# A change to a kernel

A Trainium2 kernel in raw Bass. Each change is traced through the code before it is run; then its result is given, and at the end why.

## The inputs

The reference program's inputs, by name, type and shape:

~~~text
x: float32 [16, 64, 256]
ctx_1024: float32 [16, 1601, 256]
L0_xattn_Wq: float32 [256, 256]
L0_xattn_bq: float32 [256]
L0_xattn_Wk: float32 [256, 256]
L0_xattn_bk: float32 [256]
L0_xattn_Wv: float32 [256, 256]
L0_xattn_bv: float32 [256]
L0_xattn_Wo: float32 [256, 256]
L0_xattn_bo: float32 [256]
L0_attn_weight_q: float32 [256, 256]
L0_attn_weight_k: float32 [256, 256]
L0_attn_weight_v: float32 [256, 256]
L0_attn_theta: float32 [256]
L0_ffn_in_proj_w: float32 [768, 256]
L0_ffn_in_proj_b: float32 [768]
L0_ffn_out_proj_w: float32 [256, 256]
L0_ffn_out_proj_b: float32 [256]
L0_ffn_ln1_g: float32 [256]
L0_ffn_ln1_b: float32 [256]
L0_ffn_ln2_g: float32 [256]
L0_ffn_ln2_b: float32 [256]
L0_ffn_wg: float32 [256, 8]
L0_ffn_w1: float32 [8, 256, 1024]
L0_ffn_b1: float32 [8, 1024]
L0_ffn_w2: float32 [8, 1024, 256]
L0_ffn_b2: float32 [8, 256]
L1_xattn_norm_w: float32 [256]
L1_xattn_norm_b: float32 [256]
L1_xattn_norm1_w: float32 [256]
L1_xattn_norm1_b: float32 [256]
L1_xattn_Wq: float32 [256, 256]
L1_xattn_bq: float32 [256]
L1_xattn_Wk: float32 [256, 256]
L1_xattn_bk: float32 [256]
L1_xattn_Wv: float32 [256, 256]
L1_xattn_bv: float32 [256]
L1_xattn_Wo: float32 [256, 256]
L1_xattn_bo: float32 [256]
L1_attn_input_weights: float32 [256, 256]
L1_attn_xis: float32 [256]
L1_attn_proj_matrix: float32 [256, 256]
L1_ffn_q_node_w: float32 [15, 256]
L1_ffn_q_node_b: float32 [15]
L1_ffn_q_w1: float32 [16, 256, 64]
L1_ffn_q_b1: float32 [16, 64]
L1_ffn_q_w2: float32 [16, 64, 256]
L1_ffn_q_b2: float32 [16, 256]
L1_ffn_k_node_w: float32 [15, 256]
L1_ffn_k_node_b: float32 [15]
L1_ffn_k_w1: float32 [16, 256, 64]
L1_ffn_k_b1: float32 [16, 64]
L1_ffn_k_w2: float32 [16, 64, 256]
L1_ffn_k_b2: float32 [16, 256]
L1_ffn_v_node_w: float32 [15, 256]
L1_ffn_v_node_b: float32 [15]
L1_ffn_v_w1: float32 [16, 256, 64]
L1_ffn_v_b1: float32 [16, 64]
L1_ffn_v_w2: float32 [16, 64, 256]
L1_ffn_v_b2: float32 [16, 256]
~~~

## The kernel

This version passes the check below. Parts that the changes do not touch are left out, as marked.

~~~python
from contextlib import ExitStack
import concourse.bass as bass
import numpy as np
# ... lines 4 to 9 stand in the diff
B, L, D = 16, 64, 256
S = 1601
P = 128
N = B * L
NT = N // P
KD = D // P
NC = -(-S // P)
SL = S - (NC - 1) * P
SW = -(-S // 4)
QUARTERS = [(i * SW, min(SW, S - i * SW)) for i in range(4)]
# ... lines 20 to 26 left out
H1, HD1 = 16, 16
NLEAF, NNODE, DEPTH, TREES = 16, 15, 4, 3
HALF = N // 2
# ... lines 30 to 58 left out
class Core:
    def __init__(self, nc, ctx):
        self.nc, self.sig = nc, None
        self.psum = ctx.enter_context(nc.psum_tensor("psum", [P, 8, 512], F32))
        self.params, self.packs = {}, {}
    def tensor(self, ctx, name, shape, dt=F32):
        return ctx.enter_context(self.nc.sbuf_tensor(name, shape, dt))
    def phase(self, build, *args):
        self.sig = Signals(self.nc)
        build(self, *args)
        self.sig.close()
    def load_pack(self, ctx, pack):
        tile = self.tensor(ctx, pack, [P, WIDTH[pack]])
        self.packs[pack] = tile
        at = 0
# ... lines 74 to 77 left out
    def p(self, name):
        return self.params[name]
    def w(self, name):
        return self.params[name].rearrange("p (k n) -> p k n", k=KD)
def natural(dram):
    return dram.rearrange("(t b) l d -> (b l) t d", t=NT)
def norm_vector(dve, sig, tag, scratch, src, dst, ready=(), gain=None, shift=None):
    stats, moments, var, std, rstd = scratch
    for s, v in ready:
        dve.wait_ge(s, v)
    for t in range(NT):
        dve.bn_stats(stats[:, t, :], src[:, t, :]).then_inc(sig(f"{tag}_stats"), 1)
    for t in range(NT):
        dve.wait_ge(sig(f"{tag}_stats"), t + 1)
        dve.bn_aggr(moments[:, t, :], stats[:, t, :]).then_inc(sig(f"{tag}_moments"), 1)
    dve.wait_ge(sig(f"{tag}_moments"), NT)
    dve.tensor_scalar(var[:, :], moments[:, :, 1], EPS, None, ALU.add).then_inc(sig(f"{tag}_var"), 1)
    dve.wait_ge(sig(f"{tag}_std"), 1)
    dve.reciprocal(rstd[:, :], std[:, :]).then_inc(sig(f"{tag}_rstd"), 1)
    dve.wait_ge(sig(f"{tag}_rstd"), 1)
    for t in range(NT):
        dve.tensor_scalar(dst[:, t, :], src[:, t, :], moments[:, t, 0:1], rstd[:, t:t + 1],
                          ALU.subtract, ALU.mult).then_inc(sig(f"{tag}_out"), 1)
    if gain is not None:
        dve.wait_ge(sig(f"{tag}_out"), NT)
        for t in range(NT):
            dve.tensor_tensor(dst[:, t, :], dst[:, t, :], gain, ALU.mult).then_inc(sig(f"{tag}_gained"), 1)
        for t in range(NT):
            dve.wait_ge(sig(f"{tag}_gained"), t + 1)
            dve.tensor_tensor(dst[:, t, :], dst[:, t, :], shift, ALU.add).then_inc(sig(f"{tag}_shifted"), 1)
# ... lines 108 to 110 left out
def turn_tensor(pe, core, tag, src, first, ready, free=()):
    for s, v in free:
        pe.wait_ge(s, v)
    for c in range(2):
        for s, each in ready:
            pe.wait_ge(s, 4 * (c + 1) if each else 1)
        for k in range(KD):
            for j in range(4):
                last = pe.transpose(core.psum[:, first + 2 * c + k, j * P:(j + 1) * P],
                                    src[:, 4 * c + j, k * P:(k + 1) * P], core.p("ident"))
            last.then_inc(core.sig(f"{tag}_ps"), 1)
# ... lines 122 to 125 left out
def turn_scalar(act, core, tag, dst, first, group=False):
    for c in range(2):
        act.wait_ge(core.sig(f"{tag}_ps"), 2 * c + 1)
        out, bank = dst[:, 0, c * HALF:(c + 1) * HALF], core.psum[:, first + 2 * c, :]
        if group:
            out, bank = by_group(dst, 0, c), grouped(bank)
        act.activation(out, bank, ACT.Copy).then_inc(core.sig(f"{tag}_a"), 1)
def turn_vector(dve, core, tag, dst, first, group=False):
    for c in range(2):
        dve.wait_ge(core.sig(f"{tag}_ps"), 2 * c + 2)
        out, bank = dst[:, 1, c * HALF:(c + 1) * HALF], core.psum[:, first + 2 * c + 1, :]
        if group:
            out, bank = by_group(dst, 1, c), grouped(bank)
        dve.tensor_copy(out, bank).then_inc(core.sig(f"{tag}_d"), 1)
def project_tensor(pe, core, tag, weight, src, first, src_tag, free=(), ready=()):
# ... lines 141 to 150 left out
def project_scalar(act, core, tag, dst, first, bias=None, scale=1.0):
    for c in range(2):
        act.wait_ge(core.sig(f"{tag}_ps"), 2 * c + 1)
        b = 0.0 if bias is None else bias[:, 0:1]
        act.activation(dst[:, 0, c * HALF:(c + 1) * HALF], core.psum[:, first + 2 * c, :],
                       ACT.Identity, bias=b, scale=scale).then_inc(core.sig(f"{tag}_a"), 1)
def project_vector(dve, core, tag, dst, first, bias, op=ALU.add):
    for c in range(2):
        dve.wait_ge(core.sig(f"{tag}_ps"), 2 * c + 2)
        dve.tensor_scalar(dst[:, 1, c * HALF:(c + 1) * HALF], core.psum[:, first + 2 * c + 1, :],
                          bias[:, 1:2], None, op).then_inc(core.sig(f"{tag}_d"), 1)
def both(sig, tag, v=2):
    return [(sig(f"{tag}_a"), v), (sig(f"{tag}_d"), v)]
def rows_tensor(pe, core, tag, src, weight, first, waits):
# ... lines 165 to 179 left out
def phase_topk_read(core, x, drams, cstats):
    nc, sig, ps = core.nc, core.sig, core.psum
    with ExitStack() as ctx:
# ... lines 183 to 200 left out
        fence = core.tensor(ctx, "a_fence", [P, 1])
# ... lines 202 to 205 left out
        T_BANK, V_BANK = 4, 6
        @block.sync
        def _(sp):
            sp.dma_start(x[:, :, :], natural(drams["x"])).then_inc(sig("a_x_in"), 16)
            sp.dma_start(core.packs["pk"][:, :], drams["pk"]).then_inc(sig("ident_in"), 16)
            sp.dma_start(params[:, :], drams["pa"]).then_inc(sig("a_params_in"), 16)
            def load(i, u, turn):
                for j in range(2):
                    at = bass.ds(4 * i + 2 * u + j, 1)
                    if turn is not None:
                        sp.wait_ge(sig("a_scores_ps"), 8 * i + 4 * u - 4)
                    sp.dma_start(cT[:, u, j, :, :], ctxT[at].rearrange("b (k p) s -> p (b k) s", p=P))\
                      .then_inc(sig(f"a_cT_in{u}{j}"), 16)
                for j in range(2):
                    at = bass.ds(4 * i + 2 * u + j, 1)
                    if turn is not None:
                        sp.wait_ge(sig("a_pair_read"), 2 * i + u - 1)
                        sp.wait_ge(sig("a_pair_stats"), 2 * i + u - 1)
# ... lines 224 to 299 left out
        def _(act):
# ... lines 301 to 306 left out
            def gather(i, u, first=False):
# ... lines 308 to 311 left out
                for c, (s0, w) in enumerate(QUARTERS):
                    act.wait_ge(sig("a_scores_ps"), 4 * n + c + 1)
                    act.activation(scores[:, u, s0:s0 + w], ps[:, c, 0:w], ACT.Identity,
                                   bias=pair_c[:, u:u + 1], scale=D ** -0.5).then_inc(sig("a_scores"), 1)
# ... lines 316 to 323 left out
            def take(i, u, first=False):
# ... lines 325 to 337 left out
                act.activation(read[:, bass.ds(2 * i + u, 1), :].rearrange("p a d -> p (a d)"),
                               ps[:, V_BANK, 0:D], ACT.Copy, scale=inv[:, u:u + 1]).then_inc(sig("a_read"), 1)
# ... lines 340 to 355 left out
        def _(dve):
# ... lines 357 to 367 left out
            def pair_inputs(i, u):
                t = 2 * i + u
                dve.tensor_copy(pair_c[:, u:u + 1], qbk[:, bass.ds(t, 1)]).then_inc(sig("a_pair_c"), 1)
                dve.wait_ge(sig("a_pair_c"), t + 1)
                dve.tensor_copy(pair_q[:, u, :, :], keyqT[:, :, bass.ds(t * P, P)]).then_inc(sig("a_pair_q"), 1)
            def choose(i, u, first=False):
                n = 2 * i + u
                dve.wait_ge(sig("a_scores"), 4 * n + 4)
                for r in range(TOPK // 8):
                    src = scores[:, u, :] if r == 0 else left[:, :]
# ... lines 378 to 380 left out
                    dve.max(best[:, r, :], src).then_inc(sig("a_best"), 1)
# ... lines 382 to 386 left out
                    dve.match_replace(left[:, :], best[:, r, :], src, LOWEST).then_inc(sig("a_left"), 1)
# ... lines 388 to 425 left out
def phase_retention(core, x, drams):
    nc, sig, ps = core.nc, core.sig, core.psum
    with ExitStack() as ctx:
# ... lines 429 to 439 left out
        def _(sp):
            sp.dma_start(params[:, :], drams["pb0"]).then_inc(sig("b_params_in"), 16)
# ... lines 442 to 464 left out
        def _(act):
# ... lines 466 to 472 left out
            for i in range(NT // 2):
                act.wait_ge(sig("b_v_ps"), i + 1)
                act.activation(v[:, 2 * i:2 * i + 2, :], two(ps[:, 4 + i, :]), ACT.Copy).then_inc(sig("b_v"), 1)
        @block.vector
        def _(dve):
# ... lines 478 to 483 left out
            for i in range(2):
                dve.wait_ge(sig("b_sT_ps"), i + 1)
                dve.tensor_tensor(sT[:, 4 * i:4 * i + 4, :], ps[:, i, :].rearrange("p (t n) -> p t n", t=4), decay,
                                  ALU.mult).then_inc(sig("b_sT"), 1)
# ... lines 488 to 503 left out
def phase_mha(core, x, y1, w1, w2, drams):
    nc, sig, ps = core.nc, core.sig, core.psum
    G, J = 8, 8
    with ExitStack() as ctx:
# ... lines 508 to 520 left out
        probT = core.tensor(ctx, "m_probT", [P, 2, H0, P])
# ... lines 522 to 528 left out
        def _(sp):
            sp.dma_start(params[:, :], drams["pb1"]).then_inc(sig("m_params_in"), 16)
# ... lines 531 to 582 left out
        def _(act):
# ... lines 584 to 592 left out
            for g in range(G):
# ... lines 594 to 596 left out
                act.activation(probT[:, g % 2, :, :], ps[:, 4 + g % 2, :], ACT.Copy).then_inc(sig("m_probT"), 1)
                act.wait_ge(sig("m_oT_ps"), g + 1)
                act.activation(group(oT, g)[:, 0, :, :], ps[:, 6 + g % 2, 0:P].rearrange("p (l j) -> p l j", j=J),
                               ACT.Copy).then_inc(sig("m_oT_a"), 1)
            norm_scalar(act, sig, "m_ln2", scratch2)
        @block.vector
        def _(dve):
# ... lines 604 to 612 left out
            mask = core.p("mha_mask").unsqueeze(1).broadcast_to([P, 2, 2 * P])
            def masked(g):
                u = g % 2
                dve.wait_ge(sig("m_s_ps"), g + 1)
                dve.scalar_tensor_tensor(s[:, u, :, :].rearrange("p (r m) n -> p r (m n)", r=2),
                                         ps[:, 2 * u:2 * u + 2, 0:2 * P],
                                         HD0 ** -0.5, mask, ALU.mult, ALU.add).then_inc(sig("m_s"), 1)
# ... lines 620 to 661 left out
def phase_experts(core, x, y1, w1, w2, drams):
    nc, sig, ps = core.nc, core.sig, core.psum
    with ExitStack() as ctx:
# ... lines 665 to 682 left out
        def _(sp):
            sp.dma_start(params[:, :], drams["pc"]).then_inc(sig("c_params_in"), 16)
            with sp.Fori(1, E // 2) as i:
                for u in range(2):
                    sp.wait_ge(sig("c_y_ps"), 2 * i + u - 1)
# ... lines 688 to 773 left out
        def _(dve):
# ... lines 775 to 790 left out
            dve.tensor_tensor(tmp[:, :, :], logit[:, :, :], wide(col[:, 2, :]), ALU.subtract).then_inc(sig("c_less"), 1)
# ... lines 792 to 814 left out
            def hidden(i, u, first=False):
# ... lines 816 to 818 left out
                for q in range(2):
                    dve.wait_ge(sig("c_hT_ps"), 2 * n + q + 1)
                    bias = b1[:, bass.ds(n, 1), 4 * q:4 * q + 4].rearrange("p a f -> p (a f)")
                    dve.tensor_tensor(hT[:, u, 4 * q:4 * q + 4, :], ps[:, q, :].rearrange("p (f n) -> p f n", f=4),
                                      bias.unsqueeze(2).broadcast_to([P, 4, CAP]), ALU.add).then_inc(sig("c_hT"), 1)
            def output(i, u):
                n = 2 * i + u
                dve.wait_ge(sig("c_y_ps"), n + 1)
                at = bass.ds(n, 1)
                dve.tensor_tensor(y[:, at, :].rearrange("p a d -> p (a d)"), ps[:, 2 + u, 0:D],
                                  b2[:, at, :].rearrange("p a d -> p (a d)"), ALU.add).then_inc(sig("c_y"), 1)
# ... lines 830 to 838 left out
            for t in range(NT):
                dve.wait_ge(sig("c_back_ps"), t // 2 + 1)
                dve.scalar_tensor_tensor(y2[:, t, :], ps[:, 4 + t // 2, (t % 2) * D:(t % 2 + 1) * D], gate[:, t:t + 1],
                                         y1[:, t, :], ALU.mult, ALU.add).then_inc(sig("c_y2"), 1)
            norm_vector(dve, sig, "c_ln", scratch, y2, y2, [(sig("c_y2"), NT)], core.p("ln2_g"), core.p("ln2_b"))
            for t in range(NT):
                dve.wait_ge(sig("c_ln_shifted"), t + 1)
                dve.tensor_tensor(x[:, t, :], x[:, t, :], y2[:, t, :], ALU.add).then_inc(sig("c_x"), 1)
# ... lines 847 to 856 stand in the diff
        mean = core.tensor(ctx, "d_mean", [P, B * NC])
        rstd = core.tensor(ctx, "d_rstd", [P, B * NC])
        diff = core.tensor(ctx, "d_diff", [P, B * NC])
        wk = core.tensor(ctx, "d_wk", [P, KD, D])
        wv = core.tensor(ctx, "d_wv", [P, KD, D])
# ... lines 862 to 874 stand in the diff
        negmax = core.tensor(ctx, "d_negmax", [P, 2])
        sums = core.tensor(ctx, "d_sums", [P, 2, 4, 4])
        total = core.tensor(ctx, "d_total", [P, 4])
        inv = core.tensor(ctx, "d_inv", [P, 4])
        invw = core.tensor(ctx, "d_invw", [P, P])
# ... lines 880 to 889 stand in the diff
        outT = OT
        block = ctx.enter_context(nc.Block())
        def mixed_pair(f):
            return mixed[:, :, 2 * f:2 * f + 2, :].rearrange("p h r d -> p r h d")
        def bank_pair(f):
            return ps[0:B * QL, f, :].rearrange("p (r h d) -> p r h d", r=2, h=H1)
# ... lines 896 to 903 left out
        def wait(eng, name, value):
            if not (isinstance(value, int) and value <= 0):
                eng.wait_ge(sig(name), value)
        @block.sync
        def _(sp):
            sp.dma_start(params[:, :], drams["pd"]).then_inc(sig("d_params_in"), 16)
            def load(b, u):
                sp.dma_start(rowsN[:, u, :, :], drams["ctx_rows"][bass.ds(b, 1)].rearrange("b (c p) d -> p (b c) d", p=P))\
                  .then_inc(sig(f"d_rows_in{u}"), 16)
            load(0, 0)
            load(1, 1)
# ... lines 915 to 921 stand in the diff
            for q in range(QL):
                sp.dma_start(drams["mixed"].rearrange("b (h q) d -> q b h d", q=QL)[q],
# ... lines 924 to 937 stand in the diff
                last.then_inc(sig("d_moments"), 1)
                pool.wait_ge(sig("d_moments"), b + 1)
                pool.tensor_tensor(fence[:, 1:2], mean[:, 0:1], mean[:, 0:1], ALU.add)
                for c in range(NC):
                    pool.tensor_scalar(rowsN[:, u, c, :], rowsN[:, u, c, :], moments[:, u, 0, c:c + 1],
                                       moments[:, u, 1, c:c + 1], ALU.subtract, ALU.mult).then_inc(sig("d_normed"), 1)
            def spread_queries(i, u, first=False):
                b = 2 * i + u
# ... lines 946 to 962 stand in the diff
                for u in range(2):
                    normalise(i, u)
                    spread_queries(i, u)
        @block.tensor
        def _(pe):
            pe.wait_ge(sig("d_params_in"), 16)
            for w, col in (("l1_wk", 0), ("l1_wv", 2)):
                for m in range(KD):
                    for k in range(KD):
# ... lines 972 to 999 stand in the diff
                                             wv[:, k, :], start=(k == 0), stop=(k == KD - 1))
                last.then_inc(sig("d_fill_ps"), 1)
# ... lines 1002 to 1030 stand in the diff
                    for g in range(4):
                        f = m * P + 32 * g
                        last = pe.matmul(ps[32 * g:32 * g + 32, V_BANK, m * P:(m + 1) * P], val[0:w, u, c, f:f + 32],
                                         probT[0:w, g, c, :], start=(c == 0), stop=(c == NC - 1),
                                         tile_position=(0, 32 * g))
                last.then_inc(sig("d_weigh_ps"), 1)
                wait(pe, "d_invw", quad + 1)
                pe.matmul(ps[:, V_BANK, 2 * P + m * P:3 * P + m * P], invw[:, :], core.p("ident"), start=True,
                          stop=True).then_inc(sig("d_invT_ps"), 1)
            def batch(i, u, fills=True):
                nxt = (i, 1) if u == 0 else (i + 1, 0)
                for p in range(PAIRS):
                    if p + 1 < PAIRS:
                        score(i, u, p + 1)
                    elif fills:
                        score(*nxt, 0)
                    these = list(SLOT_FILLS[p]) if fills else []
                    for t in range(4):
                        turn(i, u, p, t)
# ... lines 1050 to 1056 stand in the diff
                fill(0, 0, n)
            turn_tensor(pe, core, "d_natT", nat, 0, [(sig("d_ln1_shifted"), True)])
            project_tensor(pe, core, "d_QT", core.w("l1_wq"), natT, 0, "d_natT", ready=both(sig, "d_natT"))
            for s, n in both(sig, "d_QT"):
                pe.wait_ge(s, n)
            score(0, 0, 0)
            batches(pe, batch, lambda: batch(B // 2 - 1, 1, fills=False))
            pe.wait_ge(sig("d_out"), 2)
            for r in range(HD1):
                for m in range(KD):
                    last = pe.transpose(ps[0:B * QL, r // 2, (r % 2) * D + m * P:(r % 2) * D + (m + 1) * P],
# ... lines 1068 to 1074 stand in the diff
            act.wait_ge(sig("d_rowvar"), 1)
            act.activation(diff[:, :], rstd[:, :], ACT.Sqrt).then_inc(sig("d_rowstd"), 1)
            norm_scalar(act, sig, "d_ln0", scratch)
# ... lines 1078 to 1103 stand in the diff
                act.activation(exps[:, p % 2, s0:s0 + w], ps[:, c, 0:w], ACT.Exp, bias=negmax[:, p % 2:p % 2 + 1],
                               accum_out=sums[:, p // 4, p % 4, c:c + 1]).then_inc(sig("d_exps"), 1)
            def batch(i, u, fills=True):
                nxt = (i, 1) if u == 0 else (i + 1, 0)
                for p in range(PAIRS):
                    these = list(SLOT_FILLS[p]) if fills else []
                    for t in range(4):
                        if p + 1 < PAIRS:
                            exp(i, u, p + 1, t)
                        elif fills:
                            exp(*nxt, 0, t)
# ... lines 1115 to 1121 stand in the diff
            project_scalar(act, core, "d_QT", QT, 0, core.p("l1_bq"))
            for c in range(4):
                exp(0, 0, 0, c)
            batches(act, batch, lambda: batch(B // 2 - 1, 1, fills=False))
            for f in range(0, HD1 // 2, 2):
                act.wait_ge(sig("d_mixed_ps"), f + 1)
                act.activation(mixed_pair(f), bank_pair(f), ACT.Copy).then_inc(sig("d_mixed_a"), 1)
# ... lines 1129 to 1131 left out
        def _(dve):
# ... lines 1133 to 1149 left out
            for dst, w in ((wk, "l1_wk"), (wv, "l1_wv")):
                for k in range(KD):
                    dve.tensor_scalar(dst[:, k, :], core.w(w)[:, k, :], core.p("n_wcol")[:, k:k + 1], None, ALU.mult)\
                       .then_inc(sig("d_weights"), 1)
            dve.wait_ge(sig("d_shift_ps"), 1)
            dve.tensor_tensor(bk[:, :], ps[:, V_BANK, 0:2], core.p("l1_bk"), ALU.add).then_inc(sig("d_shift"), 1)
            dve.tensor_tensor(bv[:, :], ps[:, V_BANK, 2:4], core.p("l1_bv"), ALU.add).then_inc(sig("d_shift"), 1)
# ... lines 1157 to 1167 stand in the diff
                wait(dve, "d_exps", 4 * (n - 1))
                dve.tensor_reduce(negmax[:, p % 2:p % 2 + 1], top[:, p % 2, :], X, ALU.max, negate=True)\
                   .then_inc(sig("d_negmax"), 1)
            def take_turn(i, u, p, t):
                n = PAIRS * (2 * i + u) + p
                if t == 0 and p % 4 == 0:
                    wait(dve, "d_weigh_ps", 2 * (2 * i + u) + p // 4)
                wait(dve, "d_probT_ps", 4 * n + t + 1)
# ... lines 1176 to 1184 stand in the diff
                dve.tensor_reduce(total[:, :], sums[:, m, :, :], X, ALU.add).then_inc(sig("d_total"), 1)
                wait(dve, "d_total", quad + 1)
                dve.reciprocal(inv[:, :], total[:, :]).then_inc(sig("d_inv"), 1)
                wait(dve, "d_inv", quad + 1)
                dve.tensor_copy(invw[:, :].rearrange("p (g n) -> p g n", g=4),
                                inv[:, :].unsqueeze(2).broadcast_to([P, 4, 32])).then_inc(sig("d_invw"), 1)
            def take_heads(i, u, m):
                b = 2 * i + u
                quad = 2 * b + m
                wait(dve, "d_invT_ps", quad + 1)
                dve.tensor_copy(invT[:, :], ps[:, V_BANK, 2 * P + m * P:3 * P + m * P]).then_inc(sig("d_invT"), 1)
                wait(dve, "d_invT", quad + 1)
                dve.tensor_tensor(on[:, :], ps[:, V_BANK, m * P:(m + 1) * P], invT[:, :], ALU.mult)\
                   .then_inc(sig("d_weighed"), 1)
                wait(dve, "d_weighed", quad + 1)
                dve.tensor_scalar(even[:, :], on[:, 0:L], core.p("parity")[:, 0:1], None, ALU.mult)\
                   .then_inc(sig("d_even"), 1)
                wait(dve, "d_even", quad + 1)
                dve.scalar_tensor_tensor(OT[:, m, bass.ds(b * L, L)], on[:, L:2 * L], core.p("parity")[:, 1:2],
                                         even[:, :], ALU.mult, ALU.add).then_inc(sig("d_OT"), 1)
            def batch(i, u, fills=True):
                nxt = (i, 1) if u == 0 else (i + 1, 0)
                for p in range(PAIRS):
                    if p + 1 < PAIRS:
                        top_of(i, u, p + 1)
                    elif fills:
                        top_of(*nxt, 0)
                    if p % 4 == 3:
# ... lines 1213 to 1220 stand in the diff
            for m in range(KD):
                dve.scalar_tensor_tensor(OT[:, m, :], OT[:, m, :], bv[:, m:m + 1], QT[:, m, :], ALU.add, ALU.add)\
                   .then_inc(sig("d_out"), 1)
# ... lines 1224 to 1230 stand in the diff
            for i in range(NT // 2):
                dve.wait_ge(sig("d_proj_ps"), i + 1)
                dve.wait_ge(sig("d_res"), 2 * i + 2)
                dve.tensor_tensor(res[:, 2 * i:2 * i + 2, :], two(ps[:, i, :]), res[:, 2 * i:2 * i + 2, :], ALU.add)\
                   .then_inc(sig("d_sum"), 1)
                dve.wait_ge(sig("d_sum"), i + 1)
                dve.tensor_tensor(x[:, 2 * i:2 * i + 2, :], x[:, 2 * i:2 * i + 2, :], res[:, 2 * i:2 * i + 2, :], ALU.add)\
                   .then_inc(sig("d_x"), 1)
def phase_features(core, x, drams):
    nc, sig, ps = core.nc, core.sig, core.psum
    with ExitStack() as ctx:
# ... lines 1242 to 1248 left out
        half = core.tensor(ctx, "e_half", [P, D])
# ... lines 1250 to 1254 left out
        def _(sp):
            sp.dma_start(params[:, :], drams["pe"]).then_inc(sig("e_params_in"), 16)
# ... lines 1257 to 1264 left out
        def _(pe):
# ... lines 1266 to 1272 left out
            for c in range(2):
# ... lines 1274 to 1276 left out
                cols = slice(c * HALF, (c + 1) * HALF)
                for m in range(KD):
                    exponent(pe, 4 + 2 * c + m, m, xnT[:, :, cols], sqT[:, :, cols], HALF).then_inc(sig("e_exp_ps"), 1)
# ... lines 1280 to 1295 left out
        def _(dve):
            dve.wait_ge(sig("e_params_in"), 16)
            ab = core.p("rf_ab")
            dve.tensor_tensor(half[:, :], ab, ab, ALU.mult).then_inc(sig("e_absq"), 1)
            dve.wait_ge(sig("e_absq"), 1)
            dve.tensor_scalar(half[:, :], half[:, :], -0.5, None, ALU.mult).then_inc(sig("e_half"), 1)
            for k in range(KD):
                dve.tensor_tensor(gw[:, k, :], core.w("rf_gsT")[:, k, :], ab, ALU.mult).then_inc(sig("e_gw"), 1)
            dve.tensor_tensor(wsqT[:, :, :], core.w("rf_iwT"), core.w("rf_iwT"), ALU.mult).then_inc(sig("e_wsqT"), 1)
            norm_vector(dve, sig, "e_ln", scratch, x, xn)
            dve.wait_ge(sig("e_amp"), 1)
            dve.tensor_scalar(amp[:, 1, :], amp[:, 0, :], 256.0 ** -0.5, None, ALU.mult).then_inc(sig("e_amp2"), 1)
# ... lines 1308 to 1313 left out
            for c in range(2):
                for s, n in both(sig, "e_xnT", c + 1):
                    dve.wait_ge(s, n)
                cols = slice(c * HALF, (c + 1) * HALF)
                dve.tensor_tensor(sqT[:, :, cols], xnT[:, :, cols], xnT[:, :, cols], ALU.mult).then_inc(sig("e_sqT"), 1)
            for i in range(4):
                cols = slice((i // 2) * HALF, (i // 2 + 1) * HALF)
                dve.wait_ge(sig("e_feats_raw"), i + 1)
                dve.tensor_scalar(feats[:, i % 2, cols], feats[:, i % 2, cols], amp[:, 1, i % 2:i % 2 + 1], None,
                                  ALU.mult).then_inc(sig("e_feats"), 1)
# ... lines 1324 to 1327 left out
def phase_trees(core, x, drams):
    nc, sig, ps = core.nc, core.sig, core.psum
    HC = 8
    with ExitStack() as ctx:
# ... lines 1332 to 1342 left out
        own = core.tensor(ctx, "f_own", [P, 2, HALF])
# ... lines 1344 to 1348 left out
        probT = core.tensor(ctx, "f_probT", [P, NT, P])
# ... lines 1350 to 1360 left out
        def _(sp):
            sp.dma_start(params[:, :], drams["pf"]).then_inc(sig("f_params_in"), 16)
        @block.tensor
        def _(pe):
# ... lines 1365 to 1387 left out
            def first(n):
                j, c, h = work[n]
                cols = slice(c * HALF, (c + 1) * HALF)
# ... lines 1391 to 1399 left out
            def second(n):
                j, c, h = work[n]
                cols = slice(c * HALF, (c + 1) * HALF)
# ... lines 1403 to 1444 left out
        def _(act):
# ... lines 1446 to 1450 left out
            for j in range(TREES):
                for c in range(2):
                    cols = slice(c * HALF, (c + 1) * HALF)
                    act.wait_ge(sig("f_leafT"), 2 * j + c + 1)
                    act.activation(leafB[:, j, cols], leafT[:, j, cols], ACT.Copy).then_inc(sig("f_leafB"), 1)
# ... lines 1456 to 1466 left out
            for i in range(NT // 2):
                act.wait_ge(sig("f_val_ps"), i + 1)
                act.activation(val[:, 2 * i:2 * i + 2, :], two(ps[:, i, :]), ACT.Copy).then_inc(sig("f_val"), 1)
# ... lines 1470 to 1472 left out
            for i in range(2):
                act.wait_ge(sig("f_probT_ps"), i + 1)
                act.activation(probT[:, 4 * i:4 * i + 4, :], ps[:, 6 + i, :], ACT.Copy).then_inc(sig("f_probT"), 1)
        @block.vector
        def _(dve):
# ... lines 1478 to 1517 left out
            mask = core.p("pair_mask").unsqueeze(1).broadcast_to([P, 4, P])
            for i in range(2):
                bank = ps[:, 4 + i, :].rearrange("p (t n) -> p t n", t=4)
# ... lines 1521 to 1546 left out
        core = Core(nc, ctx)
# ... lines 1548 to 1562 left out
def store(core, x, out):
    sig = core.sig
    with ExitStack() as ctx:
        block = ctx.enter_context(core.nc.Block())
        @block.sync
        def _(sp):
            sp.dma_start(out, x[:, :, :]).then_inc(sig("x_out"), 16)
            sp.wait_ge(sig("x_out"), 16)
# ... lines 1571 to 1576 left out
def lay_out(a):
# ... lines 1578 to 1614 left out
    v["n1_w"], v["n1_b"] = rows(a["L1_xattn_norm1_w"]), rows(a["L1_xattn_norm1_b"])
    for n in "qkvo":
        v[f"l1_w{n}"] = halves(a[f"L1_xattn_W{n}"])
# ... lines 1618 to 1624 stand in the diff
    v["rf_ab"], v["rf_abcol"] = rows(a["L1_attn_xis"]), column(a["L1_attn_xis"])
    trees = "qkv"
    v["ff_nodes"] = halves(np.concatenate([a[f"L1_ffn_{n}_node_w"] for n in trees]).T)
    v["ff_nodeb"] = rows(np.concatenate([a[f"L1_ffn_{n}_node_b"] for n in trees]))
    v["ff_w1"] = np.concatenate([halves(a[f"L1_ffn_{n}_w1"].transpose(1, 0, 2).reshape(D, -1)) for n in trees], 1)
    v["ff_w2"] = np.concatenate([a[f"L1_ffn_{n}_w2"].reshape(8, P, D).transpose(1, 0, 2).reshape(P, -1)
# ... lines 1631 to 1640 left out
    for pack, parts in PACKS.items():
        for name, n in parts:
            assert v[name].shape == (P, n), (name, v[name].shape)
        packed[pack] = np.ascontiguousarray(np.concatenate([v[name] for name, _ in parts], 1))
    ctx = a["ctx_1024"]
    padded = np.zeros((B, NC * P, D), ctx.dtype)
    padded[:, 0:S] = ctx
    packed["ctx_rows"] = padded
    packed["ctxT"] = np.ascontiguousarray(ctx.transpose(0, 2, 1))
    packed["x"] = a["x"]
# ... lines 1651 to 1657 stand in the diff
    nc = _bacc.Bacc("TRN2", target_bir_lowering=False, num_devices=1)
    arrays = lay_out({k: np.asarray(v) for k, v in inputs.items()})
    drams = {}
    for name, a in arrays.items():
        arrays[name] = np.ascontiguousarray(a)
        drams[name] = nc.dram_tensor(name + "_dram", a.shape, mybir.dt.from_np(a.dtype), kind="ExternalInput").ap()
    out = nc.dram_tensor("out_dram", (B, L, D), F32, kind="ExternalOutput").ap()
    drams["mixed"] = nc.dram_tensor("mixed_dram", (B, L, D), F32, kind="Internal").ap()
# ... lines 1666 to 1668 left out
~~~

## The check

Each version is built for the chip and then run in the instruction-level simulator with its race detector on. The run must end, and the outputs must be finite and agree with the reference within bounds. A version can fail by a data race, a semaphore race, a deadlock, NaN or inf, wrong values, a read of memory that it has not written, or a refusal by the build. The simulator fills memory that was never written with NaN and refuses most reads of bytes that still belong to an earlier tile.

## Change 1, to the kernel above

~~~diff
--- before.py
+++ after.py
@@ -4,6 +4,7 @@
 from concourse import mybir
 F32 = mybir.dt.float32
 BF16 = mybir.dt.bfloat16
+F32R = mybir.dt.float32r
 ALU = mybir.AluOpType
 ACT = mybir.ActivationFunctionType
 X = mybir.AxisListType.X
@@ -847,10 +848,21 @@
 def phase_heads_read(core, x, drams, cstats):
     nc, sig, ps = core.nc, core.sig, core.psum
     PAIRS = H1 // 2
-    FILLS = 8 + 8 + 7
-    SLOT_FILLS = [range(0, 4), range(4, 8), range(8, 12), range(12, 16),
-                  range(16, 18), range(18, 20), range(20, 22), range(22, 23)]
-    T_BANK, F_BANK, V_BANK = 4, 5, 7
+    SE = S + S % 2
+    EVEN_QUARTERS = [(0, 402), (402, 400), (802, 400), (1202, 400)]
+    ORDER = [("r", g, k) for g in range(4) for k in range(KD)] + [("v", 0, 0), ("v", 1, 0)]
+    ORDER += [("k", 0, q) for q in range(4)] + [("v", c, 0) for c in range(2, 7)] + [("k", 1, q) for q in range(4)]
+    FILLS = len(ORDER)
+    SLOT_FILLS = [range(0, 4), range(4, 8), range(8, 10), range(10, 14),
+                  range(14, 16), range(16, 18), range(18, 19), range(19, 23)]
+    ROWS_END, KEYS0_END, KEYS1, VALUES_END = 8, 14, 19, 19
+    T_BANK, V_BANK = 4, 7
+    def fill_bank(n):
+        return 7 - (n if n < KEYS1 else n - KEYS1) % 2
+    def fill_before(b, n):
+        if n < 2:
+            return b - 1, n + 21
+        return b, {KEYS1: 18, KEYS1 + 1: 17}.get(n, n - 2)
     with ExitStack() as ctx:
         params = core.load_pack(ctx, "pd")
         scratch, scratch2, scratch3 = (scratch_of(core, ctx, f"d_ln{i}") for i in range(3))
@@ -862,13 +874,16 @@
         bk = core.tensor(ctx, "d_bk", [P, KD])
         bv = core.tensor(ctx, "d_bv", [P, KD])
         rowsN = core.tensor(ctx, "d_rowsN", [P, 2, NC, D])
-        rowsT = core.tensor(ctx, "d_rowsT", [P, KD, S])
-        keyT = core.tensor(ctx, "d_keyT", [P, 2, KD, S])
+        rowsT = core.tensor(ctx, "d_rowsT", [P, KD, SE])
+        keys = core.tensor(ctx, "d_keys", [P, KD, 2, SE], F32R)
         val = core.tensor(ctx, "d_val", [P, 2, NC, D])
         moments = core.tensor(ctx, "d_rowmoments", [P, 2, 2, NC])
         QT = core.tensor(ctx, "d_QT", [P, KD, N])
         OT = core.tensor(ctx, "d_OT", [P, KD, N])
-        pairq = core.tensor(ctx, "d_pairq", [P, 2, KD, 4, 2, L])
+        pairq = core.tensor(ctx, "d_pairq", [P, 2, 2, KD, 4, 2, L], F32R)
+        tileq = core.tensor(ctx, "d_tileq", [P, 2, KD, L])
+        tileqH = core.tensor(ctx, "d_tileqH", [P, 2, 2, KD, L], F32R)
+        tileqL = core.tensor(ctx, "d_tileqL", [P, 2, 2, KD, L], F32R)
         exps = core.tensor(ctx, "d_exps", [P, 2, S])
         probT = core.tensor(ctx, "d_probT", [P, 4, NC, P])
         top = core.tensor(ctx, "d_top", [P, 2, 4])
@@ -880,10 +895,13 @@
         invT = core.tensor(ctx, "d_invT", [P, P])
         on = core.tensor(ctx, "d_on", [P, P])
         even = core.tensor(ctx, "d_even", [P, L])
-        fence = core.tensor(ctx, "d_fence", [P, 3])
-        nat = core.tensor(ctx, "d_nat", [P, NT, D])
-        res = core.tensor(ctx, "d_res", [P, NT, D])
-        natT = res[:, :, :].rearrange("p t d -> p (t d)").rearrange("p (k n) -> p k n", k=KD)
+        fence = core.tensor(ctx, "d_fence", [P, 4])
+        early = probT[:, :, :, :].rearrange("p g c n -> p (g c n)")
+        nat = early[:, 0:NT * D].rearrange("p (t d) -> p t d", t=NT)
+        natT = early[:, NT * D:2 * NT * D].rearrange("p (k n) -> p k n", k=KD)
+        late = rowsN[:, :, :, :].rearrange("p u c d -> p (u c d)")
+        nat2 = late[:, 0:NT * D].rearrange("p (t d) -> p t d", t=NT)
+        res = late[:, NT * D:2 * NT * D].rearrange("p (t d) -> p t d", t=NT)
         QL = L // HD1
         mixed = probT[:, :, :, :].rearrange("p g c n -> p (g c n)")[0:B * QL, 0:H1 * D]\
             .rearrange("p (h r d) -> p h r d", h=H1, r=HD1)
@@ -915,7 +933,7 @@
             with sp.Fori(1, B // 2) as i:
                 for u in range(2):
                     b = 2 * i + u
-                    sp.wait_ge(sig("d_fill_ps"), FILLS * (b - 2) + 8)
+                    sp.wait_ge(sig("d_fill_ps"), FILLS * (b - 2) + ROWS_END)
                     load(b, u)
             sp.wait_ge(sig("d_mixed_a"), 4)
             sp.wait_ge(sig("d_mixed_d"), 4)
@@ -924,14 +942,14 @@
                              mixed[q:B * QL:QL, :, :, :].rearrange("p h r d -> p h (r d)"))\
                   .then_inc(sig("d_mixed_out"), 16)
             sp.wait_ge(sig("d_mixed_out"), 16 * QL)
-            sp.dma_start(res[:, :, :], natural(drams["mixed"])).then_inc(sig("d_nat"), 16)
+            sp.dma_start(res, natural(drams["mixed"])).then_inc(sig("d_nat"), 16)
         @block.gpsimd
         def _(pool):
             def normalise(i, u, first=False):
                 b = 2 * i + u
                 pool.wait_ge(sig(f"d_rows_in{u}"), 16 * i + 16)
                 if not first:
-                    pool.wait_ge(sig("d_fill_ps"), FILLS * (b - 2) + 8)
+                    pool.wait_ge(sig("d_fill_ps"), FILLS * (b - 2) + ROWS_END)
                 pool.tensor_tensor(fence[:, 0:1], mean[:, 0:1], mean[:, 0:1], ALU.add)
                 for n, src in enumerate((mean, rstd)):
                     last = pool.tensor_copy(moments[:, u, n, :], src[:, bass.ds(b * NC, NC)])
@@ -946,17 +964,20 @@
                 if not first:
                     pool.wait_ge(sig("d_s_ps"), 4 * PAIRS * (b - 1))
                     pool.tensor_tensor(fence[:, 2:3], mean[:, 0:1], mean[:, 0:1], ALU.add)
-                out = pairq[:, u, :, :, :, :].rearrange("p m g r q -> p (g r) m q")
-                q = QT[:, :, bass.ds(b * L, L)].unsqueeze(1).broadcast_to([P, 8, KD, L])
-                mask = core.p("head_mask").unsqueeze(2).unsqueeze(3).broadcast_to([P, 8, KD, L])
-                for m in range(KD):
-                    last = pool.tensor_tensor(out[:, :, m, :], q[:, :, m, :], mask[:, :, m, :], ALU.mult)
+                pool.wait_ge(sig("d_tileq"), b + 1)
+                pool.tensor_tensor(fence[:, 3:4], mean[:, 0:1], mean[:, 0:1], ALU.add)
+                mask = core.p("head_mask").rearrange("p (a c) -> p a c", a=2)
+                for part, q in enumerate((tileqH, tileqL)):
+                    out = pairq[:, u, part, :, :, :, :].rearrange("p m g r q -> p m (g r) q")
+                    for m in range(KD):
+                        for a in range(2):
+                            last = pool.tensor_tensor(out[:, m, 4 * a:4 * a + 4, :],
+                                                      q[:, u, a, m, :].bitcast(F32).unsqueeze(1).broadcast_to([P, 4, L]),
+                                                      mask[:, a, :].unsqueeze(2).broadcast_to([P, 4, L]), ALU.mult)
                 last.then_inc(sig("d_pairq"), 1)
             pool.wait_ge(sig("d_rstd"), 1)
             normalise(0, 0, first=True)
             normalise(0, 1, first=True)
-            for s, n in both(sig, "d_QT"):
-                pool.wait_ge(s, n)
             spread_queries(0, 0, first=True)
             spread_queries(0, 1, first=True)
             with pool.Fori(1, B // 2) as i:
@@ -972,28 +993,38 @@
                         last = pe.matmul(ps[:, V_BANK, col + m:col + m + 1], core.w(w)[:, k, m * P:(m + 1) * P],
                                          core.p("n_bcol")[:, k:k + 1], start=(k == 0), stop=(k == KD - 1))
             last.then_inc(sig("d_shift_ps"), 1)
+            def taken(b, n):
+                wait(pe, "d_fill", FILLS * b + n + 1)
+                kind, m, q = ORDER[n]
+                if kind == "k":
+                    wait(pe, "d_lows", 8 * b + 4 * m + q + 1)
             def fill(i, u, n):
                 b = 2 * i + u
-                at = FILLS * b + n
-                bank = F_BANK + (u + n) % 2
-                wait(pe, "d_fill", at - 1)
-                if n < 8:
-                    g, k = n // 2, n % 2
-                    for c in range(4 * g, min(4 * g + 4, NC)):
-                        w = P if c < NC - 1 else SL
-                        if k == 0:
+                bank = fill_bank(n)
+                kind, j, q = ORDER[n]
+                taken(*fill_before(b, n))
+                if n == 0:
+                    wait(pe, "d_weighed", 2 * (b - 1))
+                elif n == KEYS0_END:
+                    wait(pe, "d_weighed", 2 * (b - 1) + 1)
+                if kind == "r":
+                    for c in range(4 * j, min(4 * j + 4, NC)):
+                        w = P if c < NC - 1 else SL + S % 2
+                        if q == 0:
                             wait(pe, "d_normed", NC * b + c + 1)
                         last = pe.transpose(ps[:, bank, (c % 4) * P:(c % 4) * P + w],
-                                            rowsN[0:w, u, c, k * P:(k + 1) * P], core.p("ident")[0:w, 0:w])
-                elif n < 16:
-                    m, (s0, w) = (n - 8) // 4, QUARTERS[(n - 8) % 4]
-                    if n == 8:
-                        wait(pe, "d_fill", FILLS * b + 8)
+                                            rowsN[0:w, u, c, q * P:(q + 1) * P], core.p("ident")[0:w, 0:w])
+                elif kind == "k":
+                    s0, w = EVEN_QUARTERS[q]
+                    if n == KEYS0_END - 4:
+                        wait(pe, "d_fill", FILLS * b + ROWS_END)
                     for k in range(KD):
-                        last = pe.matmul(ps[:, bank, 0:w], wk[:, k, m * P:(m + 1) * P], rowsT[:, k, s0:s0 + w],
+                        last = pe.matmul(ps[:, bank, 0:w], wk[:, k, j * P:(j + 1) * P], rowsT[:, k, s0:s0 + w],
                                          start=(k == 0), stop=(k == KD - 1))
                 else:
-                    for c in range(2 * (n - 16), min(2 * (n - 16) + 2, NC)):
+                    if j == 0:
+                        wait(pe, "d_fill", FILLS * b + ROWS_END)
+                    for c in range(2 * j, min(2 * j + 2, NC)):
                         w = P if c < NC - 1 else SL
                         for k in range(KD):
                             last = pe.matmul(ps[0:w, bank, (c % 2) * D:(c % 2 + 1) * D], rowsT[:, k, c * P:c * P + w],
@@ -1002,29 +1033,33 @@
             def score(i, u, p):
                 b = 2 * i + u
                 n = PAIRS * b + p
+                m, g = p // 4, p % 4
                 if p == 0:
                     wait(pe, "d_pairq", b + 1)
-                    wait(pe, "d_fill", FILLS * b + 16)
-                for c, (s0, w) in enumerate(QUARTERS):
+                if g == 0:
+                    wait(pe, "d_lows", 8 * b + 4 * m + 4)
+                for c, (s0, w) in enumerate(EVEN_QUARTERS):
                     wait(pe, "d_exps", 4 * n + c - 3)
-                    last = pe.matmul(ps[:, c, 0:w], pairq[:, u, p // 4, p % 4, :, :], keyT[:, u, p // 4, s0:s0 + w],
-                                     start=True, stop=True)
+                    for part in range(2):
+                        last = pe.matmul(ps[:, c, 0:w], pairq[:, u, part, m, g, :, :], keys[:, m, g // 2, s0:s0 + w],
+                                         start=(part == 0), stop=(part == 1))
                     last.then_inc(sig("d_s_ps"), 1)
             def turn(i, u, p, t):
                 n = PAIRS * (2 * i + u) + p
                 if t == 0:
                     wait(pe, "d_exps", 4 * n + 4)
-                wait(pe, "d_probT", 4 * n + t)
+                wait(pe, "d_probT", 4 * n + t - 1)
                 for c in range(4 * t, min(4 * t + 4, NC)):
                     w = P if c < NC - 1 else SL
-                    last = pe.transpose(ps[0:w, T_BANK, (c % 4) * P:(c % 4 + 1) * P],
+                    last = pe.transpose(ps[0:w, T_BANK + t % 2, (c % 4) * P:(c % 4 + 1) * P],
                                         exps[:, p % 2, c * P:c * P + w], core.p("ident"))
                 last.then_inc(sig("d_probT_ps"), 1)
-            def weigh(i, u, m):
+            def weigh(i, u, m, fills):
                 b = 2 * i + u
                 quad = 2 * b + m
                 wait(pe, "d_probT", 4 * PAIRS * b + 16 * m + 16)
-                wait(pe, "d_fill", FILLS * b + FILLS)
+                wait(pe, "d_fill", FILLS * b + VALUES_END)
+                taken(*((b + 1, (KEYS0_END - 2, FILLS - 2)[m]) if fills else (b, FILLS - 2)))
                 wait(pe, "d_weighed", quad)
                 for c in range(NC):
                     w = P if c < NC - 1 else SL
@@ -1050,7 +1085,7 @@
                         if t < len(these):
                             fill(*nxt, these[t])
                     if p % 4 == 3:
-                        weigh(i, u, p // 4)
+                        weigh(i, u, p // 4, fills)
             pe.wait_ge(sig("d_weights"), 4)
             pe.wait_ge(sig("d_shift"), 2)
             for n in range(FILLS):
@@ -1068,7 +1103,7 @@
                                         OT[:, m, r:N:HD1], core.p("ident"))
                 if r % 2:
                     last.then_inc(sig("d_mixed_ps"), 1)
-            turn_tensor(pe, core, "d_outT", nat, 4, [(sig("d_ln2_shifted"), True)])
+            turn_tensor(pe, core, "d_outT", nat2, 4, [(sig("d_ln2_shifted"), True)])
             rows_tensor(pe, core, "d_proj", outT, core.w("l1_wo"), 0, both(sig, "d_outT"))
         @block.scalar
         def _(act):
@@ -1078,26 +1113,30 @@
             norm_scalar(act, sig, "d_ln1", scratch2)
             def take_fill(i, u, n):
                 b = 2 * i + u
-                bank = F_BANK + (u + n) % 2
+                bank = fill_bank(n)
+                kind, j, q = ORDER[n]
                 wait(act, "d_fill_ps", FILLS * b + n + 1)
-                if n < 8:
-                    g, k = n // 2, n % 2
-                    w = min(4 * P, S - 4 * P * g)
-                    act.activation(rowsT[:, k, 4 * P * g:4 * P * g + w], ps[:, bank, 0:w], ACT.Copy)\
+                if kind == "r":
+                    w = min(4 * P, SE - 4 * P * j)
+                    act.activation(rowsT[:, q, 4 * P * j:4 * P * j + w], ps[:, bank, 0:w], ACT.Copy)\
                        .then_inc(sig("d_fill"), 1)
-                elif n < 16:
-                    m, (s0, w) = (n - 8) // 4, QUARTERS[(n - 8) % 4]
-                    act.activation(keyT[:, u, m, s0:s0 + w], ps[:, bank, 0:w], ACT.Identity, bias=bk[:, m:m + 1])\
-                       .then_inc(sig("d_fill"), 1)
+                elif kind == "k":
+                    s0, w = EVEN_QUARTERS[q]
+                    for half in range(2):
+                        r = slice(64 * half, 64 * half + 64)
+                        last = act.activation(keys[r, j, half, s0:s0 + w], ps[r, bank, 0:w], ACT.Identity,
+                                              bias=bk[r, j:j + 1])
+                    last.then_inc(sig("d_fill"), 1)
                 else:
-                    c = 2 * (n - 16)
+                    c = 2 * j
                     if c + 1 < NC:
                         act.activation(val[:, u, c:c + 2, :], two(ps[:, bank, :]), ACT.Copy).then_inc(sig("d_fill"), 1)
                     else:
                         act.activation(val[0:SL, u, c, :], ps[0:SL, bank, 0:D], ACT.Copy).then_inc(sig("d_fill"), 1)
             def exp(i, u, p, c):
                 n = PAIRS * (2 * i + u) + p
-                s0, w = QUARTERS[c]
+                s0, w = EVEN_QUARTERS[c]
+                w = min(w, S - s0)
                 if c == 0:
                     wait(act, "d_negmax", n + 1)
                     wait(act, "d_probT_ps", 4 * (n - 1))
@@ -1115,7 +1154,7 @@
                         if t < len(these):
                             take_fill(*nxt, these[t])
             for n in range(FILLS):
-                if n == 8:
+                if n == ROWS_END:
                     act.wait_ge(sig("d_shift"), 2)
                 take_fill(0, 0, n)
             turn_scalar(act, core, "d_natT", natT, 0)
@@ -1157,11 +1196,10 @@
             norm_vector(dve, sig, "d_ln0", scratch, x, nat)
             norm_vector(dve, sig, "d_ln1", scratch2, nat, nat, [(sig("d_ln0_out"), NT)], core.p("n_wrow"),
                         core.p("n_brow"))
-            turn_vector(dve, core, "d_natT", natT, 0)
-            project_vector(dve, core, "d_QT", QT, 0, core.p("l1_bq"))
             def top_of(i, u, p):
                 n = PAIRS * (2 * i + u) + p
-                for c, (s0, w) in enumerate(QUARTERS):
+                for c, (s0, w) in enumerate(EVEN_QUARTERS):
+                    w = min(w, S - s0)
                     wait(dve, "d_s_ps", 4 * n + c + 1)
                     dve.tensor_reduce(top[:, p % 2, c:c + 1], ps[:, c, 0:w], X, ALU.max).then_inc(sig("d_top"), 1)
                 wait(dve, "d_top", 4 * n + 4)
@@ -1176,9 +1214,33 @@
                 g = p % 4
                 if t < 3:
                     dve.tensor_copy(probT[:, g, 4 * t:4 * t + 4, :],
-                                    ps[:, T_BANK, :].rearrange("p (c n) -> p c n", c=4)).then_inc(sig("d_probT"), 1)
+                                    ps[:, T_BANK + t % 2, :].rearrange("p (c n) -> p c n", c=4)).then_inc(sig("d_probT"), 1)
                 else:
-                    dve.tensor_copy(probT[0:SL, g, NC - 1, :], ps[0:SL, T_BANK, 0:P]).then_inc(sig("d_probT"), 1)
+                    dve.tensor_copy(probT[0:SL, g, NC - 1, :], ps[0:SL, T_BANK + 1, 0:P]).then_inc(sig("d_probT"), 1)
+            def take_lows(i, u, m, q):
+                b = 2 * i + u
+                n = ORDER.index(("k", m, q))
+                bank = fill_bank(n)
+                s0, w = EVEN_QUARTERS[q]
+                wait(dve, "d_fill", FILLS * b + n + 1)
+                for half in range(2):
+                    r, o = slice(64 * half, 64 * half + 64), slice(64 - 64 * half, 128 - 64 * half)
+                    last = dve.scalar_tensor_tensor(keys[o, m, half, s0:s0 + w], ps[r, bank, 0:w], bk[r, m:m + 1],
+                                                    keys[r, m, half, s0:s0 + w].bitcast(F32), ALU.add, ALU.subtract)
+                last.then_inc(sig("d_lows"), 1)
+            def tile_queries(i, u):
+                b = 2 * i + u
+                wait(dve, "d_pairq", b - 1)
+                cols = bass.ds(b * L, L)
+                for a in range(2):
+                    src = slice(64 * a, 64 * a + 64)
+                    for o in (slice(0, 64), slice(64, 128)):
+                        dve.tensor_copy(tileq[o, a, :, :], QT[src, :, cols]).then_inc(sig("d_tileq_whole"), 1)
+                wait(dve, "d_tileq_whole", 4 * b + 4)
+                dve.tensor_copy(tileqH[:, u, :, :, :], tileq[:, :, :, :]).then_inc(sig("d_tileqH"), 1)
+                wait(dve, "d_tileqH", b + 1)
+                dve.tensor_tensor(tileqL[:, u, :, :, :], tileq[:, :, :, :], tileqH[:, u, :, :, :].bitcast(F32),
+                                  ALU.subtract).then_inc(sig("d_tileq"), 1)
             def inverses(i, u, m):
                 quad = 2 * (2 * i + u) + m
                 wait(dve, "d_exps", 4 * PAIRS * (2 * i + u) + 16 * m + 16)
@@ -1213,8 +1275,21 @@
                         inverses(i, u, p // 4)
                     for t in range(4):
                         take_turn(i, u, p, t)
+                        if p % 4 == 3 and fills:
+                            take_lows(*nxt, p // 4, t)
                     if p % 4 == 3:
                         take_heads(i, u, p // 4)
+                    if p == 4 and not (isinstance(i, int) and i + 1 == B // 2):
+                        tile_queries(i + 1, u)
+            for m in range(KD):
+                for q in range(4):
+                    take_lows(0, 0, m, q)
+            turn_vector(dve, core, "d_natT", natT, 0)
+            project_vector(dve, core, "d_QT", QT, 0, core.p("l1_bq"))
+            for s, n in both(sig, "d_QT"):
+                dve.wait_ge(s, n)
+            tile_queries(0, 0)
+            tile_queries(0, 1)
             top_of(0, 0, 0)
             batches(dve, batch, lambda: batch(B // 2 - 1, 1, fills=False))
             dve.wait_ge(sig("d_OT"), 2 * B)
@@ -1224,7 +1299,7 @@
             for f in range(1, HD1 // 2, 2):
                 dve.wait_ge(sig("d_mixed_ps"), f + 1)
                 dve.tensor_copy(mixed_pair(f), bank_pair(f)).then_inc(sig("d_mixed_d"), 1)
-            norm_vector(dve, sig, "d_ln2", scratch3, res, nat, [(sig("d_nat"), 16)], core.p("n1_w"), core.p("n1_b"))
+            norm_vector(dve, sig, "d_ln2", scratch3, res, nat2, [(sig("d_nat"), 16)], core.p("n1_w"), core.p("n1_b"))
             turn_vector(dve, core, "d_outT", outT, 4)
             for t in range(NT):
                 dve.tensor_tensor(res[:, t, :], res[:, t, :], core.p("l1_bo"), ALU.add).then_inc(sig("d_res"), 1)
@@ -1618,7 +1693,8 @@
     for n in ("bq", "bk", "bv"):
         v[f"l1_{n}"] = column(a[f"L1_xattn_{n}"])
     v["l1_bo"] = rows(a["L1_xattn_bo"])
-    v["head_mask"] = np.where(p[:, None] // HD1 == np.arange(8)[None, :], HD1 ** -0.5, 0).astype(np.float32)
+    own = (p[:, None] // HD1 == np.arange(8)[None, :]) | ((p[:, None] + 64) % P // HD1 == np.arange(8)[None, :])
+    v["head_mask"] = np.where(own, HD1 ** -0.5, 0).astype(np.float32)
     v["parity"] = (p[:, None] // HD1 % 2 == np.arange(2)[None, :]).astype(np.float32)
     v["rf_gsT"] = halves(a["L1_attn_proj_matrix"].T)
     v["rf_iwT"] = halves(a["L1_attn_input_weights"].T)
@@ -1651,7 +1727,7 @@
     packed["moe_w1"] = a["L0_ffn_w1"]
     packed["moe_w2"] = a["L0_ffn_w2"]
     return packed
-STOP = 6
+STOP = 4
 def kernel(**inputs):
     import concourse.bacc as _bacc
     from concourse.bass_utils import run_bass_kernel_spmd as _run
~~~

### Trace

1. Hunks in order.
- `F32R` is added.
- New constants: `SE` = 1602, `EVEN_QUARTERS`, `ORDER` (8 r, v0, v1, 4 k0, v2..v6, 4 k1 = 23 = `FILLS`). Fill banks become 7/6; transposes use banks 4/5.
- `keys`, `pairq`, `tileqH`, `tileqL` are F32R; `tileq` is `[P, 2, KD, L]`.
- `nat`, `natT` alias `probT`; `nat2`, `res` alias `rowsN`.
- SP and pool waits use `ROWS_END` = 8, the same value.
- Pool builds `pairq` from `tileqH/L` after `d_tileq`; its `d_QT` waits go.
- PE: `taken`, `fill`, two-part `score`, two-bank `turn`, new `weigh` waits.
- ACT `take_fill` writes half-partition keys; `exp` clips the width.
- DVE: `take_lows` (`d_lows`), `tile_queries` (`d_tileq_whole`, `d_tileqH`, `d_tileq`); `turn_vector` and `project_vector` move later.
- `head_mask` doubled; `STOP` 6 to 4, its use left out.

2. Does the builder get matching ranks in `tile_queries`? `tileq[o, a, :, :]` is [64, 2, 64], matching `QT[src, :, cols]`. `tileqH` is `[P, 2, 2, KD, L]`, so `tileqH[:, u, :, :, :]` is [128, 2, 2, 64], and `tileq[:, :, :, :]` is [128, 2, 2, 64]. In the pool, `q[:, u, a, m, :]` is [128, 64], broadcast to [128, 4, 64], as `out[:, m, 4a:4a+4, :]`. Shapes agree.

3. SBUF per partition, change in bytes: `rowsT` +8; `keys` 2·2·1602·4 = 25632 against `keyT` 25616, +16; `pairq` 8192 to 16384, +8192; `tileq` 1024; `tileqH`, `tileqL` 4096; `nat`, `res` −16384; `fence` +4. Net −3044, so space shrinks.

4. Fill banks. n = 0..18: bank 7 for even n, 6 for odd. n = 19..22: 7, 6, 7, 6. `fill_before`: n=0 gives (b−1, 21), bank 7; n=1 gives (b−1, 22), bank 6; 19 gives 18 (7); 20 gives 17 (6); 21 gives 19; 22 gives 20. Each names the last fill on the same bank, and `taken` adds `d_lows` for key fills. For b=0, n=0: waits 23·(−1)+22 = −1 and −8+4+2+1 = −1, both skipped.

5. Bank 7 is also `V_BANK`. Initial use by the shift matmuls is closed by `pe.wait_ge(sig("d_shift"), 2)` before the fills. In batch b, `weigh` m=0 follows p=3 fills 10..13 of b+1 and waits `taken(b+1, 12)`: `d_fill` and `d_lows` ≥ 8(b+1)+3. Next bank-7 fill is 14, which waits `d_weighed` ≥ 2b+1, the last reader of bank 7 for quad 2b; `d_invT` is waited before that instruction. `weigh` m=1 waits fill 21; fill 0 of b+2 waits 2(b+1). Batch 0's fill 0 of b+1=1 waits 0. Closed.

6. Deadlock around p=3? PE: score(p+1), then turn t, fill 10+t. Fill 12 waits `d_lows` for fill 10. DVE: `top_of`, `inverses`, then `take_turn` t=0, `take_lows` q=0, which needs ACT's take of fill 10, after `exp(4, 0)`, which needs `d_negmax` from `top_of`, already issued. `inverses` m=0 needs exps of pair 3, done in p=2. Turn t=2 waits `d_probT` ≥ 4n+1, the t=0 copy, on bank 4; turn t=0 waits 4n−1, the previous pair's t=2 copy, bank 4; t=1 waits 4n, t=3 copy, bank 5. At p=7, `score(nxt, 0)` waits `d_lows` 8(b+1)+4, done at p=3. At p=3, `score(p=4)` waits 8b+8, done in the previous batch. Prologue: DVE takes lows before `turn_vector`, PE fills before `turn_tensor`; orders match. No cycle.

7. `keys` has one slot only. Is k0 of b+1 written while score pair 3 of b reads `keys[:, 0]`? Score(3) is issued at p=2; ACT's write waits `d_fill_ps` of fill 10, a later matmul, and the Trainium skill, PSUM — Partial Sum Buffer, states that matmuls complete in program order. k1 (fill 19, p=7) follows score(7) issued at p=6. DVE's writes follow `d_fill`. Closed on matmul order.

8. `take_lows`: ACT writes `keys[r, j, half]`, DVE reads it after `d_fill` and writes `keys[o, m, half]`. Half 0 writes partitions 64..127 of slot 0, half 1 writes 0..63 of slot 1; disjoint from each other's reads. ACT's two reads are done before DVE reads the bank; the increment sits on the second ACT instruction only, on a FIFO queue. The SBUF inputs `bk[r]`, `keys[r]` start on the same partition; one tensor input is PSUM. Output shifted by 64 partitions: the Trainium skill does not say it is refused.

9. Values. Pair g uses slot g//2; `tileq[o, a]` holds features 64a.. on both halves; mask columns 4a..4a+3 with p or p+64 select head 4a+c in both halves. High+low keys times high+low queries sum to the full product. Column 1601: `rowsN` row 65 of chunk 12 is loaded padding, normalised with `mean`/`rstd` on all partitions; the lines writing those partitions are left out. `exp` and `top_of` clip it.

10. `tileq` is single-slotted. Prologue: `tile_queries(0, 0)` ends with the `tensor_tensor` reading `tileq`, incrementing `d_tileq` to 1. `tile_queries(0, 1)` starts with `wait(dve, "d_pairq", 0)`, skipped as an int ≤ 0, and its first `tensor_copy` writes `tileq[0:64, 0]` at once. No wait on `d_tileq` lies between. Is a same-engine write after read ordered? The Trainium skill, VectorE: DVE Perf Modes, names read-after-write as the hazard and says the next op waits for the pipe to empty on output hazards; it warns that this is no data-visibility fence. The kernel itself guards such cases: `wait(dve, "d_exps", ...)` are cross-engine, while `left`, `total`, `even` rewrites are covered by chains. This is the first open candidate, but as write-after-read on one in-order engine it is weak: the passing `norm_vector` then `res += l1_bo` case has intervening waits, so it gives no evidence either way.

11. `tileqH[:, u]` rewritten for b waits `d_pairq` ≥ b−1, pool done with b−2. Called in batch b−2 at p=4; pool b waits `d_s_ps` ≥ 32(b−1), end of batch b−2's scores. Pool b precedes `normalise(b+1)`, needed by PE in batch b; `pairq` b needed at p=7 of batch b−1. No cycle. Batch 14 and 15 skip only with int i = 7; `batches` is left out.

12. Aliases. `probT` first written by `take_turn` after `d_probT_ps`, behind PE reads of `nat`, `natT`. `res` DMA waits `d_mixed_out`, after all `rowsN` reads; `nat2` follows `d_nat`. Closed.

13. Legality of F32R: widths 402/400 are even, producers write F32R directly, the full 128 output partitions are used. The care suggests known rules; the Trainium skill does not list them.

14. Weighing. The counted waits close. The unguarded rewrite of `tileq` in step 10 occurs on every run, with no semaphore between a read and the following write; a race detector that needs waits within an engine flags it. Refusal over F32R or wrong values through `STOP` rank lower. The forecast is a data race on `tileq`, with a pass close behind.

Verdict before the run: it fails with a data race (chance of passing: 42 in 100).

### Result

The version failed with a data race.

~~~text
RaceCondition: Single-core race (core 0)
WRITE(d_tileq) without proper synchronization with prior op READ(d_tileq) which is DVE instruction #828, but this WRITE is only synchronized with DVE instructions through #827.
Prior Instruction I-7941 : DVE TensorTensor wait:S[d_tileqH]>=1 out=[dt.float32r@d_tileqL_set:[[512, 128], [1, 256]]] in=[dt.float32@d_tileq_set:[[256, 128], [1, 256]], dt.float32@d_tileqH_set:[[512, 128], [1, 256]]] op=AluOpType.subtract  update:S[d_tileq]++1
Current Instruction I-7942 : DVE TensorCopy out=[dt.float32@d_tileq_set:[[256, 64], [1, 128]]] in=[dt.float32@d_QT_set+64:[[2048, 64], [1024, 2], [1, 64]]]  update:S[d_tileq_whole]++1
~~~

## Why change 1 failed

Another version passed the same check. Against the failing version:

~~~diff
--- before.py
+++ after.py
@@ -963,9 +963,9 @@
                 b = 2 * i + u
                 if not first:
                     pool.wait_ge(sig("d_s_ps"), 4 * PAIRS * (b - 1))
-                    pool.tensor_tensor(fence[:, 2:3], mean[:, 0:1], mean[:, 0:1], ALU.add)
+                wait(pool, "d_pairq", b)
                 pool.wait_ge(sig("d_tileq"), b + 1)
-                pool.tensor_tensor(fence[:, 3:4], mean[:, 0:1], mean[:, 0:1], ALU.add)
+                pool.tensor_tensor(fence[:, 2:3], mean[:, 0:1], mean[:, 0:1], ALU.add)
                 mask = core.p("head_mask").rearrange("p (a c) -> p a c", a=2)
                 for part, q in enumerate((tileqH, tileqL)):
                     out = pairq[:, u, part, :, :, :, :].rearrange("p m g r q -> p m (g r) q")
@@ -1231,6 +1231,7 @@
             def tile_queries(i, u):
                 b = 2 * i + u
                 wait(dve, "d_pairq", b - 1)
+                wait(dve, "d_tileq", b)
                 cols = bass.ds(b * L, L)
                 for a in range(2):
                     src = slice(64 * a, 64 * a + 64)
@@ -1727,7 +1728,7 @@
     packed["moe_w1"] = a["L0_ffn_w1"]
     packed["moe_w2"] = a["L0_ffn_w2"]
     return packed
-STOP = 4
+STOP = 6
 def kernel(**inputs):
     import concourse.bacc as _bacc
     from concourse.bass_utils import run_bass_kernel_spmd as _run
~~~

The race is a write-after-read on the single-slot `tileq`, on VectorE. The prologue calls `tile_queries(0, 0)` and `tile_queries(0, 1)` back to back. The first call ends with the `tensor_tensor` that reads `tileq[:, :, :, :]` and increments `d_tileq` (I-7941). The second call opens with `wait(dve, "d_pairq", b - 1)`, which has value 0 for b = 1 and is skipped. Its first `tensor_copy` then overwrites `tileq[0:64, 0]` (I-7942; the `+64` on `d_QT` is `b * L`). The last wait on this engine is `d_tileqH>=1`, which likely gives "through #827", one short of the reader, #828.

The rule comes from the message: queue order on VectorE does not count as synchronization, and the write needs a wait or an explicit drain that covers the earlier read. These lines are new in this change.

The repair adds `wait(dve, "d_tileq", b)`. For b = 1 it waits for 1, the increment carried by the reader itself, so it orders the pair and is a cure. The passing version also differs in two places that the message does not concern: `spread_queries` gains `wait(pool, "d_pairq", b)` and keeps a single fence write, and `STOP` returns to 6. The added VectorE wait was not run alone.

Harm on a chip is unsettled and not run. The Trainium skill, VectorE: DVE Perf Modes, reports stale data for same-engine read-after-write and says an instruction that is not held starts earlier, but it gives no measurement for write-after-read.

The trace in hindsight. Step 10 found the pair and the skipped `d_pairq` wait; step 14 ranked it first. Step 10's doubt, "it is weak", is settled: the detector flags this same-engine write-after-read, which no wait covers. The doubts of steps 8 and 13 (output shifted by 64 partitions, F32R operands) are settled for the build, which accepted them. The passing version keeps those lines; that says nothing about the chip. Step 9 (statistics of the padding row), step 11 (`batches`) and step 14 (`STOP`) rested on left-out lines. Step 13 was a guess from the author's care. The trace named no second fault. It did not examine the pool prologue, where `spread_queries(0, 0)` and `spread_queries(0, 1)` both write `fence[:, 3:4]` with no printed wait on the first write. The passing version's `wait(pool, "d_pairq", b)` likely closes such a pair, but no message shown reports it.

To carry over. When a raw Bass change adds a single-slot scratch tensor that one engine fills and reads, trace back-to-back prologue calls with real values. A wait skipped at 0 can leave the next call's first write with no wait on the previous call's last read, which the race detector flags even on the same engine.
